# Row-padded layout for the three wide weight matrices, a shifted second hidden buffer, and a shallower activation ring

A Trainium2 kernel in raw Bass, reviewed for correctness before it was run.

## The reference

~~~python
import numpy as np
import jax
import jax.numpy as jnp
def _softmax(x, axis=-1):
    return jax.nn.softmax(x, axis=axis)
def _gelu(x):
    return jax.nn.gelu(x, approximate=True)
def _silu(x):
    return jax.nn.silu(x)
def _sigmoid(x):
    return jax.nn.sigmoid(x)
def _layernorm(x, axis=-1, eps=1e-05):
    m = jnp.mean(x, axis=axis, keepdims=True)
    v = jnp.var(x, axis=axis, keepdims=True)
    return (x - m) / jnp.sqrt(v + eps)
def _scatter_add(tgt, idx, src, axis=0):
    return tgt.at[idx].add(src)
def _segment_sum(src, seg, n):
    return jax.ops.segment_sum(src, seg, n)
kernel_name = 'mk_macaron_d1_jaxref_r4_378d84'
def setup_inputs(seed: int=0):
    np.random.seed(seed)
    _w = jnp.asarray
    def _L0_attn_setup():
        import jax, jax.numpy as jnp
        import numpy as np
        import math
        B, L, D, N2 = (8, 1024, 256, 32)
        def s4d_kernel(log_dt, log_A_real, A_imag, C_real, C_imag, length):
            dt = jnp.exp(log_dt)[:, None]
            A = -jnp.exp(log_A_real) + 1j * A_imag
            dtA = A * dt
            C = (C_real + 1j * C_imag) * (jnp.exp(dtA) - 1.0) / A
            t = jnp.arange(length, dtype=jnp.float32)
            vand = jnp.exp(dtA[:, :, None] * t)
            K = 2.0 * jnp.einsum('dn,dnl->dl', C, vand).real
            return K
        key = jax.random.key(seed)
        ks = jax.random.split(key, 6)
        x = jax.random.normal(ks[0], (B, L, D), dtype=jnp.float32)
        log_dt = jax.random.uniform(ks[1], (D,), minval=math.log(0.001), maxval=math.log(0.1)).astype(jnp.float32)
        log_A_real = jnp.log(0.5 * jnp.ones((D, N2), jnp.float32))
        A_imag = math.pi * jnp.broadcast_to(jnp.arange(N2, dtype=jnp.float32), (D, N2))
        C_real = jax.random.normal(ks[2], (D, N2), dtype=jnp.float32)
        C_imag = jax.random.normal(ks[3], (D, N2), dtype=jnp.float32)
        W = jax.random.normal(ks[4], (D, D), dtype=jnp.float32) / jnp.sqrt(jnp.float32(D))
        b = jax.random.normal(ks[5], (D,), dtype=jnp.float32) * 0.01
        return dict(x=x, log_dt=log_dt, log_A_real=log_A_real, A_imag=A_imag, C_real=C_real, C_imag=C_imag, W=W, b=b)
    _L0_attn_in = _L0_attn_setup()
    def _L0_ffn_setup():
        import jax, jax.numpy as jnp
        import numpy as np
        D_IN, D_HID = (256, 1024)
        def _ternary(key, shape):
            return jax.random.randint(key, shape, -1, 2).astype(jnp.float32)
        def _tlin(x, w, s):
            return jnp.einsum('bsi,oi->bso', x, w) * s
        key = jax.random.key(seed)
        ks = jax.random.split(key, 12)
        inv = lambda fan: 1.0 / np.sqrt(fan).astype(np.float32)
        return {'x': jax.random.normal(ks[0], (4, 512, D_IN), dtype=jnp.float32), 'w1_w': _ternary(ks[1], (D_HID, D_IN)), 'w1_s': jax.random.uniform(ks[2], (D_HID,), dtype=jnp.float32) * inv(D_IN), 'w2_w': _ternary(ks[3], (D_HID, D_IN)), 'w2_s': jax.random.uniform(ks[4], (D_HID,), dtype=jnp.float32) * inv(D_IN), 'h1_w': _ternary(ks[5], (D_HID, D_HID)), 'h1_s': jax.random.uniform(ks[6], (D_HID,), dtype=jnp.float32) * inv(D_HID), 'h2_w': _ternary(ks[7], (D_HID, D_HID)), 'h2_s': jax.random.uniform(ks[8], (D_HID,), dtype=jnp.float32) * inv(D_HID), 'w3_w': _ternary(ks[9], (D_IN, D_HID)), 'w3_s': jax.random.uniform(ks[10], (D_IN,), dtype=jnp.float32) * inv(D_HID)}
    _L0_ffn_in = _L0_ffn_setup()
    _d = {'L0_attn_x': _L0_attn_in['x'], 'L0_attn_log_dt': _L0_attn_in['log_dt'], 'L0_attn_log_A_real': _L0_attn_in['log_A_real'], 'L0_attn_A_imag': _L0_attn_in['A_imag'], 'L0_attn_C_real': _L0_attn_in['C_real'], 'L0_attn_C_imag': _L0_attn_in['C_imag'], 'L0_attn_W': _L0_attn_in['W'], 'L0_attn_b': _L0_attn_in['b'], 'L0_ffn_w1_w': _L0_ffn_in['w1_w'], 'L0_ffn_w1_s': _L0_ffn_in['w1_s'], 'L0_ffn_w2_w': _L0_ffn_in['w2_w'], 'L0_ffn_w2_s': _L0_ffn_in['w2_s'], 'L0_ffn_h1_w': _L0_ffn_in['h1_w'], 'L0_ffn_h1_s': _L0_ffn_in['h1_s'], 'L0_ffn_h2_w': _L0_ffn_in['h2_w'], 'L0_ffn_h2_s': _L0_ffn_in['h2_s'], 'L0_ffn_w3_w': _L0_ffn_in['w3_w'], 'L0_ffn_w3_s': _L0_ffn_in['w3_s']}
    _x0 = _d['L0_attn_x']
    _d['L0_attn_x'] = jax.random.normal(jax.random.fold_in(jax.random.key(seed), 1), (4, 1024, 256), dtype=_x0.dtype)
    del _x0
    return _d
def reference(L0_attn_x, L0_attn_log_dt, L0_attn_log_A_real, L0_attn_A_imag, L0_attn_C_real, L0_attn_C_imag, L0_attn_W, L0_attn_b, L0_ffn_w1_w, L0_ffn_w1_s, L0_ffn_w2_w, L0_ffn_w2_s, L0_ffn_h1_w, L0_ffn_h1_s, L0_ffn_h2_w, L0_ffn_h2_s, L0_ffn_w3_w, L0_ffn_w3_s):
    def _L0_attn_ref(x, log_dt, log_A_real, A_imag, C_real, C_imag, W, b):
        import jax, jax.numpy as jnp
        import numpy as np
        import math
        B, L, D, N2 = (8, 1024, 256, 32)
        def s4d_kernel(log_dt, log_A_real, A_imag, C_real, C_imag, length):
            dt = jnp.exp(log_dt)[:, None]
            A = -jnp.exp(log_A_real) + 1j * A_imag
            dtA = A * dt
            C = (C_real + 1j * C_imag) * (jnp.exp(dtA) - 1.0) / A
            t = jnp.arange(length, dtype=jnp.float32)
            vand = jnp.exp(dtA[:, :, None] * t)
            K = 2.0 * jnp.einsum('dn,dnl->dl', C, vand).real
            return K
        Bb, Ll, Dd = x.shape
        K = s4d_kernel(log_dt, log_A_real, A_imag, C_real, C_imag, Ll)
        n_fft = 2 * Ll
        x_t = jnp.transpose(x, (0, 2, 1))
        k_f = jnp.fft.rfft(K, n=n_fft)
        x_f = jnp.fft.rfft(x_t, n=n_fft)
        y = jnp.fft.irfft(x_f * k_f[None], n=n_fft)[:, :, :Ll]
        y = jnp.transpose(y, (0, 2, 1))
        y = jax.nn.gelu(y, approximate=False)
        return y @ W.T + b
    def _L0_ffn_ref(x, w1_w, w1_s, w2_w, w2_s, h1_w, h1_s, h2_w, h2_s, w3_w, w3_s):
        import jax, jax.numpy as jnp
        import numpy as np
        D_IN, D_HID = (256, 1024)
        def _ternary(key, shape):
            return jax.random.randint(key, shape, -1, 2).astype(jnp.float32)
        def _tlin(x, w, s):
            return jnp.einsum('bsi,oi->bso', x, w) * s
        h = jax.nn.silu(_tlin(x, w1_w, w1_s)) * _tlin(x, w2_w, w2_s)
        h = jax.nn.gelu(_tlin(h, h1_w, h1_s), approximate=False)
        h = jax.nn.gelu(_tlin(h, h2_w, h2_s), approximate=False)
        return _tlin(h, w3_w, w3_s)
    x = L0_attn_x
    x = x + 0.5 * _L0_ffn_ref(_layernorm(x, axis=-1), L0_ffn_w1_w, L0_ffn_w1_s, L0_ffn_w2_w, L0_ffn_w2_s, L0_ffn_h1_w, L0_ffn_h1_s, L0_ffn_h2_w, L0_ffn_h2_s, L0_ffn_w3_w, L0_ffn_w3_s)
    x = x + _L0_attn_ref(_layernorm(x, axis=-1), L0_attn_log_dt, L0_attn_log_A_real, L0_attn_A_imag, L0_attn_C_real, L0_attn_C_imag, L0_attn_W, L0_attn_b)
    x = x + 0.5 * _L0_ffn_ref(_layernorm(x, axis=-1), L0_ffn_w1_w, L0_ffn_w1_s, L0_ffn_w2_w, L0_ffn_w2_s, L0_ffn_h1_w, L0_ffn_h1_s, L0_ffn_h2_w, L0_ffn_h2_s, L0_ffn_w3_w, L0_ffn_w3_s)
    return x
_drawn_inputs = setup_inputs
def setup_inputs(seed=0):
    import zlib
    import numpy as np
    out = dict(_drawn_inputs(seed))
    spreads = {'L0_attn_log_A_real': (-0.6931471824645996, 0.2)}
    factors = {}
    for name, (base, spread) in spreads.items():
        noise = np.random.default_rng([zlib.crc32(name.encode()), seed]).standard_normal(out[name].shape)
        drawn = base * np.exp(spread * noise) if base else spread * noise
        out[name] = jnp.asarray(drawn.astype(out[name].dtype))
    for name, factor in factors.items():
        out[name] = (out[name] * factor).astype(out[name].dtype)
    return out
~~~

## The kernel before

This version passed the check below.

Parts that the change does not touch are left out, as marked.

~~~python
from contextlib import ExitStack
import concourse.bass as bass
import numpy as np
from concourse import mybir
ALU = mybir.AluOpType
ACT = mybir.ActivationFunctionType
F32 = mybir.dt.float32
F32R = mybir.dt.float32r
I32 = mybir.dt.int32
AX_X = mybir.AxisListType.X
P = 128
B, L, D, N2, HID = 4, 1024, 256, 32, 1024
TOK = L // 2
TILES = 2 * B
ALL = 2 * TILES
J = TOK // P
KD = D // P
KH = HID // P
EPS = 1e-5
MAGIC = 1.5 * 2.0 ** 23
TWO_PI_DOWN = float(np.nextafter(np.float32(2 * np.pi), np.float32(0)))
PI_DOWN = TWO_PI_DOWN / 2
INV_TWO_PI = float(1 / (2 * np.pi))
LOG2E, LN2_HI, LN2_LO = 1.4426950408889634, 0.693359375, -2.12194440e-4
A8 = L // P
SEEDS = 10
EXPS = SEEDS // 2
NV, NU = 8, 4
PIECE = 16
PIECES = P // PIECE
SPAN = NU * NV
CHUNK = 2048
LINE = 512
WEIGHTS = (2 * KD + 2 * KH) * HID + KH * D
N_CHUNKS = WEIGHTS // CHUNK
AHEAD = 4
FIRST = {0: slice(0, 256), 2: slice(256, 512), 4: slice(512, 1024)}
WARM_UP = 4
PER_U = 3 * KH
ACT_SLOTS = 3
FREQ = (0, 4, 2, 6, 1, 5, 3, 7)
NEG = (3, 6, 7)
C_C, C_S, C_NCI, C_CD, C_SD = 0, 8, 16, 24, 25
C_M, C_N, C_H, C_RE, C_IM, C_NRE = 26, 27, 28, 30, 31, 32
C_C4, C_S4, C_CA, C_SA = 33, 34, 35, 37
N_SMALL = 39
def groups():
    i = np.arange(P)
    return [i, 255 - i, 511 - i, 256 + i, 1023 - i, 768 + i, 512 + i, 767 - i]
def shape_constants():
    i = np.arange(P)
    two = np.pi * np.outer(2 * i + 1, i) / 256
    four = np.pi * np.outer(2 * i + 1, 2 * i + 1) / 512
    c2, s2 = np.cos(two), np.sin(two)
    s2[:, 0] = (-1.0) ** i
    tables = np.stack([c2, s2, c2.T, s2.T, np.cos(four), np.sin(four)], 1)
    f = 8 * i[:, None] + np.array(FREQ)[None, :]
    c, s = np.cos(np.pi * f / (2 * L)) / L, np.sin(np.pi * f / (2 * L)) / L
    c[0, 0], s[0, 0] = 0.5 / L, 0.0
    ci = c.copy()
    ci[0, 0] = 0.0
    cd, sd = c[:, 0].copy(), s[:, 0].copy()
    cd[0], sd[0] = 0.0, 0.5 / L
    s = s * np.array([-1.0 if b in NEG else 1.0 for b in FREQ])
# ... lines 65 to 67 left out
    eighth = [np.pi * (2 * n + 1) / 2048 for n in (i, 255 - i)]
    cols = [c, s, -ci, cd[:, None], sd[:, None],
            np.stack([2.0 * is_re, -2.0 * (1 - is_re), half == 0, half == 1, is_re, 1 - is_re, -is_re], 1),
            np.cos(quarter)[:, None], np.sin(quarter)[:, None],
            np.stack([np.cos(e) for e in eighth], 1), np.stack([np.sin(e) for e in eighth], 1)]
    return {"tables": tables, "small": np.concatenate(cols, 1), "ident": np.eye(P), "flip": np.eye(P)[::-1]}
def at_u(T, k):
    return T * PER_U + k + 1
# ... lines 76 to 105 left out
TABLES = {(2, 17): 0, (2, 19): 1, (2, 21): 2, (2, 23): 3, (3, 9): 4, (3, 11): 5, (3, 15): 6, (3, 17): 7}
FACTORS = {(2, 18): 0, (2, 20): 1, (2, 22): 2, (3, 8): 3, (3, 10): 4, (3, 14): 5, (3, 16): 6, (3, 18): 7}
MASKED = {(2, 19): 0, (2, 21): 1, (2, 23): 2, (3, 9): 3, (3, 11): 4, (3, 15): 5, (3, 17): 6, (3, 19): 7}
MULTIPLIED = {(2, 21): 0, (2, 23): 1, (3, 8): 2, (3, 11): 3, (3, 13): 4, (3, 17): 5, (3, 19): 6, (3, 21): 7}
# ... lines 110 to 118 left out
NORMS = norm_calls()
def build(nc, a, out):
    ctx = ExitStack()
    with ctx:
        def sem(name):
            return ctx.enter_context(nc.semaphore(name))
        def scratch(name, shape):
            return nc.dram_tensor(name, shape, F32, kind="Internal").ap()
        x1_d, x2_d = scratch("x1_d", (TILES * TOK, D)), scratch("x2_d", (TILES * TOK, D))
        z2_d = scratch("z2_d", (TILES * TOK, D))
        w_d = scratch("w_d", (P, WEIGHTS))
        k_d = scratch("k_d", (P, 8, 4, D))
        t_d = scratch("t_d", (P, 8 * D))
        arena_bytes = (nc.sbuf_usable_end - nc.sbuf_base - 64) // 32 * 32
        arena = ctx.enter_context(nc.sbuf_tensor("arena", [P, arena_bytes // 4], F32))
        base = (nc.sbuf_base - arena_bytes + 31) // 32 * 32
        size = lambda shape: 4 * int(np.prod(shape[1:]))
        def zone(start, *tensors):
            made = []
            for name, shape, *dt in tensors:
                made.append(nc.alloc_sbuf_tensor_at(name, shape, dt[0] if dt else F32, offset=base + start))
                start += (size(shape) + 31) // 32 * 32
            assert start <= arena_bytes - 32, (start, arena_bytes)
            return (*made, start)
        scales, small, single, LAST = zone(0, ("scales", [P, 4, KH]), ("small", [P, N_SMALL]), ("single", [P, 4]))
        LAST += (LINE - 64 - base - LAST) % LINE
        w3, FRONT = zone(LAST, ("w3", [P, KH, D], F32R))
        raw_3, _ = zone(LAST, ("raw_3", [P, KH * D]))
        flag, expo, FRONT = zone(FRONT, ("flag", [P, 1], I32), ("expo", [P, J]))
        assert (base + FRONT) % LINE == 0
        w1, w2, h1, h2, W0 = zone(FRONT, ("w1", [P, KD, HID], F32R), ("w2", [P, KD, HID], F32R),
                                  ("h1", [P, KH, HID], F32R), ("h2", [P, KH, HID], F32R))
        raws, _ = zone(FRONT, ("raws", [P, WEIGHTS - KH * D]))
        assert _ == W0
        s3, ident, flip, X0 = zone(W0, ("s3", [P, D]), ("ident", [P, P]), ("flip", [P, P]))
        assert (base + X0) % LINE == 0
        count, warm, ones = (single[:, i:i + 1] for i in range(3))
        wmax = single[:, 3:4]
        hid_a_hi, hid_a_lo, hid_b_hi, hid_b_lo, xin, act_o, gz, Z0 = zone(
            X0, ("hid_a_hi", [P, KH, TOK], F32R), ("hid_a_lo", [P, KH, TOK], F32R),
            ("hid_b_hi", [P, KH, TOK], F32R), ("hid_b_lo", [P, KH, TOK], F32R),
            ("xin", [P, J, D]), ("act_o", [P, ACT_SLOTS, TOK]), ("gz", [P, J, D]))
        HB = X0 + 2 * 4 * KH * TOK
        zf, low, _ = zone(HB, ("zf", [P, KD, TOK]), ("low", [P, CHUNK], I32))
        assert _ <= HB + 4 * KH * TOK
        gated = gz[:, :, :].rearrange("p j d -> p (j d)").rearrange("p (m n) -> p m n", m=2)
        zhi, zlo = hid_b_hi[:, 0:KD], hid_b_lo[:, 0:KD]
        zb, wb, fb, tt, ks, tables, stats, mv, vare, rstd, _ = zone(
            Z0, ("zb", [P, 8, D]), ("wb", [P, 8, D]), ("fb", [P, 8, D]), ("tt", [P, 4, D]),
            ("ks", [P, 2, 4, D]), ("tables", [P, 6, P]), ("stats", [P, J, 6]), ("mv", [P, J, 2]), ("vare", [P, J]),
            ("rstd", [P, J]))
        TAB0 = Z0 + 4 * D * (8 + 8 + 8 + 4 + 8)
        C2F, S2F, C2T, S2T, C4, S4 = range(6)
        ga = fb[:, :, :].rearrange("p u d -> p (u d)").rearrange("p (k t) -> p k t", k=KD)
        wt, bias = tt[:, 0:KD], tt[:, KD]
        par, _ = zone(TAB0, ("par", [P, 5, P]))
        tmp, ea, ek, er, et, _ = zone(
            Z0, ("tmp", [P, 21, P]), ("ea", [P, SEEDS, P]), ("ek", [P, EXPS, P]), ("er", [P, EXPS, P]),
            ("et", [P, EXPS, P]))
        vre, vim, ure, uim, ZS = zone(
            Z0, ("vre", [P, 2, P, NV]), ("vim", [P, 2, P, NV]), ("ure", [P, 2, P, NU]), ("uim", [P, 2, P, NU]))
        assert _ <= ZS
        sn, cs, x12, _ = zone(ZS, ("sn", [P, SEEDS, P]), ("cs", [P, SEEDS, P]), ("x12", [P, 2, P]))
        assert _ <= TAB0
        xt, et1, et2, _ = zone(ZS, ("xt", [P, 2, P, NU]), ("et1", [P, P, NU]), ("et2", [P, P, NU]))
        gm, tab, gr, pt, _ = zone(ZS, ("gm", [P, PIECE, 2, SPAN]), ("tab", [P, 2, PIECE, SPAN]),
                                  ("gr", [P, PIECE, SPAN]), ("pt", [P, PIECE, SPAN]))
        assert _ <= TAB0
        ct, _ = zone(TAB0, ("ct", [P, 2, P, 3]))
        kt = zb[:, :, :].rearrange("p u d -> p (u d)").rearrange("p (g r j a) -> p g r j a", g=4, j=2, a=A8)
        ps = ctx.enter_context(nc.psum_tensor("ps", [P, 8, 512], F32))
        s_w = {c: sem(f"s_w{c}") for c in range(2, N_CHUNKS)}
        s_first = [sem(f"s_first{n}") for n in range(len(FIRST))]
        s_x0, s_blank, s_zj, s_ztj, s_zfj = (sem(n) for n in ("s_x0", "s_blank", "s_zj", "s_ztj", "s_zfj"))
        s_ident, s_const, s_par, s_taps, s_tab = (sem(n) for n in ("s_ident", "s_const", "s_par", "s_taps", "s_tab"))
        s_placed, s_raw_d, s_raw, s_scales, s_ahead = (sem(n) for n in (
            "s_placed", "s_raw_d", "s_raw", "s_scales", "s_ahead"))
        s_one, s_low, s_wmax, s_wsum, s_flag, s_s3 = (sem(n) for n in (
            "s_one", "s_low", "s_wmax", "s_wsum", "s_flag", "s_s3"))
        s_step, s_arg, s_fun, s_seed, s_copied, s_units, s_tabled, s_turned, s_factor, s_masked = (sem(n) for n in (
            "s_step", "s_arg", "s_fun", "s_seed", "s_copied", "s_units", "s_tabled", "s_turned", "s_factor", "s_masked"))
# ... lines 200 to 202 left out
        s_half = sem("s_half")
        s_zt, s_zhi, s_zlo, s_u, s_act, s_gate, s_ghi, s_glo, s_hi, s_split, s_o, s_upd, s_x = (sem(n) for n in (
            "s_zt", "s_zhi", "s_zlo", "s_u", "s_act", "s_gate", "s_ghi", "s_glo", "s_hi", "s_split", "s_o", "s_upd",
            "s_x"))
        s_zb, s_dv, s_r4, s_rb, s_ef, s_cpe, s_xe, s_ei, s_sce, s_uvp = (sem(n) for n in (
            "s_zb", "s_dv", "s_r4", "s_rb", "s_ef", "s_cpe", "s_xe", "s_ei", "s_sce", "s_uvp"))
        s_of, s_cpo, s_ab, s_oi, s_sco, s_inv, s_yt, s_tr, s_g, s_pj, s_x2, s_x2st = (sem(n) for n in (
            "s_of", "s_cpo", "s_ab", "s_oi", "s_sco", "s_inv", "s_yt", "s_tr", "s_g", "s_pj", "s_x2", "s_x2st"))
        s_prod, s_pre, s_preo, s_wt, s_xc, s_bias = (sem(n) for n in (
            "s_prod", "s_pre", "s_preo", "s_wt", "s_xc", "s_bias"))
        s_mir, s_l1k, s_turn, s_kfin = (sem(n) for n in ("s_mir", "s_l1k", "s_turn", "s_kfin"))
        s_ksl = [sem("s_ksl0"), sem("s_ksl1")]
        s_kst = [sem("s_kst0"), sem("s_kst1")]
        block = ctx.enter_context(nc.Block())
        def turned(i):
            return ks[:, i % 2] if i < 6 else tt[:, :, :] if i == 6 else fb[:, 0:4]
        def bank(i, n=1):
            return ps[:, i:i + n, :].rearrange("p a b -> p (a b)")
        def units(i):
            return ps[:, i, :].rearrange("p (u d) -> p u d", u=2)
        def rows(dram, tile):
            return dram[tile * TOK:(tile + 1) * TOK, :].rearrange("(j p) d -> p j d", p=P)
        def chunk(c):
            return slice(c * CHUNK, (c + 1) * CHUNK)
        def raw(c):
            return raws[:, chunk(c)] if c < N_CHUNKS - 1 else raw_3[:, :]
        def place(c):
            at = c * CHUNK
            for t in (w1, w2, h1, h2, w3):
                flat = t[:, :, :].rearrange("p k n -> p (k n)")
                n = flat.shape[1]
                if at < n:
                    return flat[:, at:at + CHUNK]
                at -= n
        @block.sync
        def _(sp):
            def load_weights(first, last):
                for c in range(first, last):
                    sp.dma_start(raw(c), a["weights"][:, chunk(c)]).then_inc(s_w[c], 16)
            by_columns = lambda t: t[:, 0:2 * CHUNK].rearrange("p (k n) -> p k n", n=HID)
            sp.dma_start(gz[:, 0:2], rows(a["x"], 0)[:, 0:2]).then_inc(s_x0, 16)
            sp.dma_start(gz[:, 2:4], rows(a["x"], 0)[:, 2:4]).then_inc(s_xg, 16)
            sp.dma_start(ident[:, :], a["ident"]).then_inc(s_ident, 16)
            for n, cols in enumerate(FIRST.values()):
                if n == 2:
                    sp.dma_start(scales[:, :, :], a["scales"]).then_inc(s_scales, 16)
                sp.dma_start(by_columns(raws)[:, :, cols], by_columns(a["weights"])[:, :, cols]).then_inc(s_first[n], 16)
            sp.dma_start(s3[:, :], a["w3_s"]).then_inc(s_const, 16)
            sp.dma_start(small[:, :], a["small"]).then_inc(s_const, 16)
            load_weights(2, N_CHUNKS)
            sp.dma_start(par[:, :, :], a["s4d"]).then_inc(s_par, 16)
            sp.dma_start(xin[:, :, :], rows(a["x"], 0)).then_inc(s_xr, 16)
            sp.dma_start(flip[:, :], a["flip"]).then_inc(s_taps, 16)
            sp.wait_ge(s_flag, 1)
            with sp.If(sp.value_load(flag[0:1, 0:1], min_val=0, max_val=0xFFF * P) != 0):
                sp.dma_start(w_d, a["weights"]).then_inc(s_raw_d, 16)
                sp.wait_ge(s_raw_d, 16)
                sp.wait_ge(s_placed, N_CHUNKS)
                sp.wait_ge(s_ahead, AHEAD)
                at = 0
                for t in (w1, w2, h1, h2, w3):
                    flat = t[:, :, :].rearrange("p k n -> p (k n)")
                    sp.dma_start(flat.bitcast(F32), w_d[:, at:at + flat.shape[1]]).then_inc(s_raw, 16)
                    at += flat.shape[1]
                sp.wait_ge(s_raw, 16 * 5)
            def store_x(T):
                sp.wait_ge(s_x, T + 1)
                sp.dma_start(rows(x1_d if T < TILES else out, T % TILES), xin[:, :, :]).then_inc(s_xst, 16)
            def source(T):
                return rows(a["x"] if T < TILES else x2_d, T % TILES)
            def load_next(T):
                if T + 1 < ALL:
                    if T + 1 >= TILES and T % 2 == 1:
                        sp.wait_ge(s_x2st, 32 * ((T + 1 - TILES) // 2 + 1))
                    sp.wait_ge(s_glo, at_gate(T, KH - 1))
                    sp.dma_start(gz[:, :, :], source(T + 1)).then_inc(s_xg, 16)
            def load_residual(T):
                if 1 <= T <= TILES:
                    sp.wait_ge(s_z2, T)
                    sp.dma_start(rows(z2_d, T - 1), xin[:, :, :]).then_inc(s_z2st, 16)
                    sp.wait_ge(s_z2st, 16 * T)
                elif T > TILES:
                    sp.wait_ge(s_xst, 16 * T)
                if T:
                    sp.dma_start(xin[:, :, :], source(T)).then_inc(s_xr, 16)
            def store_taps(i):
                sp.wait_ge(s_kfin, i + 1)
                sp.dma_start(k_d[:, i], turned(i)).then_inc(s_kst[i % 2], 16)
# ... lines 291 to 358 left out
            for j in range(J):
                sp.wait_ge(s_x, ALL + j)
                sp.dma_start(rows(out, TILES - 1)[:, j], xin[:, j]).then_inc(s_xst, 16)
            sp.wait_ge(s_xst, 16 * (ALL - 1 + J))
        @block.gpsimd
        def _(pool):
            G = nc.gpsimd
# ... lines 366 to 405 left out
        def _(act):
            A = nc.scalar.activation
            def hidden(T, k, func, scale):
                if k < KH:
                    act.wait_ge(s_half, at_gate(T, k))
                else:
                    act.wait_ge(s_u, at_u(T, k))
                if k < ACT_SLOTS:
                    if T:
                        act.wait_ge(s_split, at_split(T - 1, k + PER_U - ACT_SLOTS))
                elif k - ACT_SLOTS < KH:
                    act.wait_ge(s_gate, at_gate(T, k - ACT_SLOTS))
                else:
                    act.wait_ge(s_split, at_split(T, k - ACT_SLOTS))
                source = 2 * (k % 2) if k < KH else k % 4
                A(act_o[:, k % ACT_SLOTS], bank(source), func, scale=scale).then_inc(s_act, 1)
            def load_table(func):
                A(warm[:, :], scales[:, 0, 0:1], func)
            def gated_high(T, m):
                act.wait_ge(s_gate, at_gate(T, m))
                A(hid_a_hi[:, m], gated[:, m % 2], ACT.Copy).then_inc(s_ghi, 1)
            def z_high(T):
                act.wait_ge(s_zt, T)
                A(zhi.rearrange("p k n -> p (k n)"), bank(0, 2), ACT.Copy).then_inc(s_zhi, 1)
            def z_first():
                for j in range(J):
                    act.wait_ge(s_ztj, j + 1)
                    A(zf[:, :, j * P:(j + 1) * P], ps[:, j, 0:KD * P].rearrange("p (k t) -> p k t", k=KD),
                      ACT.Copy).then_inc(s_zfj, 1)
            def sines():
# ... lines 436 to 442 left out
            def prepare(T, k):
# ... lines 444 to 463 left out
                if T == 2 and k == 10:
                    act.wait_ge(s_tabled, 1)
                    act.wait_ge(s_units, 1)
                    act.wait_ge(s_copied, 10)
                    A(xt[:, 0], uim[:, 0], ACT.Copy, scale=small[:, C_NRE:C_NRE + 1])
                    A(xt[:, 1], ure[:, 0], ACT.Copy, scale=small[:, C_RE:C_RE + 1]).then_inc(s_turned, 1)
                if (T, k) in MASKED:
                    n = MASKED[T, k]
# ... lines 472 to 474 left out
                    for j in range(2):
                        last = A(gm[:, :, j], gr[:, :, :], ACT.Copy, scale=small[:, C_H + j:C_H + j + 1])
                    last.then_inc(s_masked, 1)
            def copy_even(c):
# ... lines 479 to 490 left out
            def scale_odd(c):
# ... lines 492 to 494 left out
                A(fb[:, 0:2], units(7), ACT.Copy, scale=small[:, C_S4:C_S4 + 1])
                A(fb[:, 2:4], units(6), ACT.Copy, scale=small[:, C_S4:C_S4 + 1]).then_inc(s_sco, 1)
            def gelus(c):
                act.wait_ge(s_tr, c)
# ... lines 499 to 533 left out
            def round_weights(c):
                act.wait_ge(s_low, max(c, 1))
                A(place(c), raw(c), ACT.Copy).then_inc(s_placed, 1)
            act.wait_ge(s_one, 1)
            A(warm[:, :], ones[:, :], ACT.Silu)
# ... lines 539 to 568 left out
        def _(dve):
            V = nc.vector
# ... lines 571 to 907 left out
            def gather_odd_again():
                marked()
                both = lambda t: t.rearrange("p (g u) d -> p g (u d)", u=2)
                x = both(wb[:, :, :])
                o = both(fb[:, :, :])
# ... lines 913 to 997 left out
                        inverse_even_again(first)
                if second:
                    if k == 8:
                        products(second, 4)
                        products(second, 5)
                    if k in (9, 10):
                        products(second, k - 3)
                    if k == 11:
                        gather_odd(second)
                    if k == 12:
                        gather_odd_again()
                    if k == 15:
                        inverse_odd(second)
                    if k in (16, 17):
                        unrotate(k - 16)
                    if k == 18:
                        join(second)
                    if k == 19:
                        join_again()
            def check_weights(c):
                if c > 1:
                    dve.wait_ge(s_w[c], 16)
                words = raw(c).bitcast(I32)
                if c == 1:
                    V.tensor_tensor(low[:, :], raw(0).bitcast(I32), words, ALU.bitwise_or).then_inc(s_low, 1)
                else:
                    dve.wait_ge(s_low, c - 1)
                    V.tensor_tensor(low[:, :], low[:, :], words, ALU.bitwise_or).then_inc(s_low, 1)
            def weigh_bits():
                done = N_CHUNKS - 1
                for n in (CHUNK // 2, CHUNK // 4):
                    dve.wait_ge(s_low, done)
                    V.tensor_tensor(low[:, 0:n], low[:, 0:n], low[:, n:2 * n], ALU.bitwise_or).then_inc(s_low, 1)
                    done += 1
                part = low[:, 0:CHUNK // 4]
                dve.wait_ge(s_low, done)
                V.tensor_scalar(part, part, 0xFFF, None, ALU.bitwise_and).then_inc(s_low, 1)
                dve.wait_ge(s_low, done + 1)
                V.tensor_reduce(wmax[:, 0:1], part, AX_X, ALU.max).then_inc(s_wmax, 1)
            def gate(T, m):
                dve.wait_ge(s_act, at_u(T, m))
                dve.wait_ge(s_u, at_u(T, m))
                if m >= 2:
                    dve.wait_ge(s_glo, at_gate(T, m - 2))
                elif T:
                    dve.wait_ge(s_x, T)
                V.scalar_tensor_tensor(gated[:, m % 2], bank(2 * (m % 2) + 1), scales[:, 1, m:m + 1],
                                       act_o[:, m % ACT_SLOTS], ALU.mult, ALU.mult).then_inc(s_gate, 1)
            def gated_low(T, m):
                dve.wait_ge(s_ghi, at_gate(T, m))
                V.tensor_tensor(hid_a_lo[:, m], gated[:, m % 2], hid_a_hi[:, m].bitcast(F32),
                                ALU.subtract).then_inc(s_glo, 1)
            def split(T, k):
                hi, lo = (hid_b_hi, hid_b_lo) if k < 2 * KH else (hid_a_hi, hid_a_lo)
                source = act_o[:, k % ACT_SLOTS]
                dve.wait_ge(s_act, at_u(T, k))
                V.tensor_copy(hi[:, k % KH], source).then_inc(s_hi, 1)
# ... lines 1055 to 1060 left out
            def arrived(j):
                if j == 0:
                    dve.wait_ge(s_x0, 16)
                if j == 2:
                    dve.wait_ge(s_xg, 16)
            V.memset(act_o[:, 0], 0.0).then_inc(s_blank, 1)
            norm_begin(gz, "first", 0, arrived)
            dve.wait_ge(s_rstd, 1)
            for j in range(J):
                V.tensor_scalar(gz[:, j], gz[:, j], mv[:, j, 0:1], rstd[:, j:j + 1], ALU.subtract,
                                ALU.mult).then_inc(s_zj, 1)
            for n in range(len(FIRST)):
                dve.wait_ge(s_first[n], 16)
            check_weights(1)
            for T in range(ALL):
# ... lines 1076 to 1111 left out
                if T < ALL - 1:
                    dve.wait_ge(s_o, T + 1)
                    V.tensor_tensor(gz[:, :, :], bank(2, 2).rearrange("p (j d) -> p j d", j=J),
                                    s3[:, :].unsqueeze(1).to_broadcast([P, J, D]), ALU.mult).then_inc(s_upd, 1)
                    dve.wait_ge(s_upd, T + 1)
                    dve.wait_ge(s_xr, 16 * (T + 1))
                    V.tensor_tensor(xin[:, :, :], xin[:, :, :], gz[:, :, :], ALU.add).then_inc(s_x, 1)
            dve.wait_ge(s_xr, 16 * ALL)
            for j in range(J):
                dve.wait_ge(s_o, ALL + j)
                V.tensor_tensor(gz[:, j], ps[:, 4 + j, 0:D], s3[:, :], ALU.mult).then_inc(s_upd, 1)
                dve.wait_ge(s_upd, ALL + j)
                V.tensor_tensor(xin[:, j], xin[:, j], gz[:, j], ALU.add).then_inc(s_x, 1)
        @block.tensor
        def _(pe):
            MM = nc.tensor.matmul
            def transpose_z(T):
                pe.wait_ge(s_z, T)
                for k in range(KD):
                    for j in range(J):
                        last = nc.tensor.transpose(ps[:, k, j * P:(j + 1) * P], gz[:, j, k * P:(k + 1) * P],
                                                   ident[:, :])
                last.then_inc(s_zt, 1)
            def transpose_first():
                for j in range(J):
                    pe.wait_ge(s_zj, j + 1)
                    for k in range(KD):
                        last = nc.tensor.transpose(ps[:, j, k * P:(k + 1) * P], gz[:, j, k * P:(k + 1) * P],
                                                   ident[:, :])
                    last.then_inc(s_ztj, 1)
            def warm_up():
                pe.wait_ge(s_blank, 1)
                for _ in range(WARM_UP):
                    MM(bank(7), act_o[:, 0, 0:P], act_o[:, 0], start=True, stop=True)
            def product(o, weight, cols, act_, n, dt, after=None):
                for k in range(n):
                    if after:
                        after(k)
                    for i, part in enumerate(act_):
                        last = MM(o, weight[:, k, cols].bitcast(dt), part[:, k].bitcast(dt),
                                  start=(k == 0 and i == 0), stop=(k == n - 1 and i == len(act_) - 1))
                return last
            def layer_one(T, m, dt):
                if T == 0 and m in FIRST:
                    pe.wait_ge(s_first[list(FIRST).index(m)], 16)
                if m == 0:
                    if T:
                        pe.wait_ge(s_zhi, T)
                        pe.wait_ge(s_zlo, T)
                    else:
                        pe.wait_ge(s_zfj, J)
                elif m == 1:
                    if T:
                        pe.wait_ge(s_upd, T)
                else:
                    pe.wait_ge(s_act, at_u(T, m - 2))
                cols, o = slice(m * P, (m + 1) * P), 2 * (m % 2)
                z_parts = (zhi, zlo) if T else (zf[:, :, :],)
                first = lambda c: raw(c).rearrange("p (k n) -> p k n", k=KD)
                product(bank(o), w1 if T else first(0), cols, z_parts, KD, dt).then_inc(s_half, 1)
                if m >= 2:
                    pe.wait_ge(s_gate, at_gate(T, m - 2))
                product(bank(o + 1), w2 if T else first(1), cols, z_parts, KD, dt).then_inc(s_u, 1)
            def of_hidden(k):
                weight, source = (h1, (hid_a_hi, hid_a_lo)) if k < 2 * KH else (h2, (hid_b_hi, hid_b_lo))
                return weight, slice(k % KH * P, (k % KH + 1) * P), source
            def hidden(T, k, dt):
                if k < KH + 4:
                    pe.wait_ge(s_gate, at_gate(T, KH - 2 + (k - KH) // 2))
                else:
                    pe.wait_ge(s_act, at_u(T, k - 4))
                ready = None
                if k == KH:
                    ready = lambda kk: pe.wait_ge(s_glo, at_gate(T, kk))
                if k == 2 * KH:
                    ready = lambda kk: pe.wait_ge(s_split, at_split(T, KH + kk))
                weight, cols, source = of_hidden(k)
                product(bank(k % 4), weight, cols, source, KH, dt, ready).then_inc(s_u, 1)
            def sum_bits():
                pe.wait_ge(s_one, 1)
                pe.wait_ge(s_wmax, 1)
                MM(ps[0:1, 4, 0:1], wmax, ones[:, :], start=True, stop=True).then_inc(s_wsum, 1)
            def hidden_ahead(k):
                pe.wait_ge(s_gate, at_gate(0, KH - 2 + (k - KH) // 2))
                weight, cols, (hi, lo) = of_hidden(k)
                for kk in range(KH):
                    if k == KH:
# ... lines 1199 to 1201 left out
                    if k == KH + AHEAD - 1 and kk == KH - 2:
                        sum_bits()
                    MM(bank(k % 4), weight[:, kk, cols], hi[:, kk], start=kk == 0, stop=False)
                    if kk < KH - 1:
                        MM(bank(k % 4), weight[:, kk, cols], lo[:, kk], start=False, stop=False)
            def hidden_end(k, done):
                weight, cols, (hi, lo) = of_hidden(k)
                MM(bank(k % 4), weight[:, KH - 1, cols], lo[:, KH - 1], start=False, stop=True).then_inc(done, 1)
            def layer_three(T, dt):
                pe.wait_ge(s_act, at_u(T, PER_U - 1))
                for j in range(J):
                    o = ps[:, 2 + j // 2, (j % 2) * D:(j % 2 + 1) * D]
                    for k in range(KH):
                        if j == 0:
                            pe.wait_ge(s_split, at_split(T, 2 * KH + k))
                        for i, part in enumerate((hid_a_hi, hid_a_lo)):
                            last = MM(o, part[:, k, j * P:(j + 1) * P].bitcast(dt), w3[:, k].bitcast(dt),
                                      start=(k == 0 and i == 0), stop=(k == KH - 1 and i == 1))
                last.then_inc(s_o, 1)
            def layer_three_last(dt):
                T = ALL - 1
                pe.wait_ge(s_x2, B)
                def steps_of(j, first, last_):
                    for k in range(first, last_):
                        pe.wait_ge(s_split, at_split(T, 2 * KH + k))
                        for i, part in enumerate((hid_a_hi, hid_a_lo)):
                            last = MM(ps[:, 4 + j, 0:D], part[:, k, j * P:(j + 1) * P].bitcast(dt), w3[:, k].bitcast(dt),
                                      start=(k == 0 and i == 0), stop=(k == KH - 1 and i == 1))
                    return last
# ... lines 1231 to 1234 left out
            def multiply_taps(n):
                pe.wait_ge(s_masked, n + 1)
                for i in range(PIECE):
                    r, g = divmod(n * PIECE + i, 4)
                    width = 2 * SPAN
                    at = r % 8 * width
                    last = MM(ps[SPAN * g:SPAN * (g + 1), 4 + r // 8, at:at + width], tab[:, n % 2, i],
                              gm[:, i].rearrange("p j a -> p (j a)"), start=True, stop=True)
                last.then_inc(s_tap, 1)
            def mirror_taps():
# ... lines 1245 to 1249 left out
                last.then_inc(s_mir, 1)
            def flat(x):
                return x.rearrange("p u d -> p (u d)")
            def quarters(o, sine, cosine, x, done):
# ... lines 1254 to 1257 left out
            def whole(o, table_, x, done=None):
                last = MM(bank(o), tables[:, table_], flat(x), start=True, stop=True)
                if done:
                    last.then_inc(done, 1)
# ... lines 1262 to 1292 left out
            def transpose_y(c):
                pe.wait_ge(s_yt, c)
                for k in range(KD):
                    for u in range(8):
                        last = nc.tensor.transpose(ps[:, 4 + 2 * k + u // 4, (u % 4) * P:(u % 4 + 1) * P],
                                                   zb[:, u, k * P:(k + 1) * P], ident[:, :])
                last.then_inc(s_tr, 1)
            def project(c):
                pe.wait_ge(s_g, c)
                pe.wait_ge(s_wt, 32 * c)
                for u in range(8):
                    o = ps[:, 4 + u // 2, (u % 2) * D:(u % 2 + 1) * D]
                    for k in range(KD):
                        last = MM(o, ga[:, k, u * P:(u + 1) * P], wt[:, k], start=(k == 0), stop=(k == KD - 1))
                last.then_inc(s_pj, 1)
            def spectral(T, k):
# ... lines 1309 to 1323 left out
            def feed_forward(dt, made):
                for T in range(ALL):
# ... lines 1326 to 1329 left out
                    for k in range(KH if T else KH + made, PER_U):
                        if T == 0 and k == 2 * KH:
                            pe.wait_ge(s_placed, N_CHUNKS)
                        if (T, k) in MULTIPLIED:
                            multiply_taps(MULTIPLIED[T, k])
# ... lines 1335 to 1359 left out
            with pe.Else():
                for k in range(KH, KH + AHEAD):
                    hidden_end(k, s_ahead)
                pe.wait_ge(s_raw, 16 * 5)
                feed_forward(F32, 0)
def spectrum_at(i):
    return slice(2 * i, 2 * i + 2) if i < 4 else slice(2 * (i - 4), 2 * (i - 4) + 2)
NAMES = {"x": (TILES * TOK, D), "weights": (P, WEIGHTS), "scales": (P, 4, KH), "w3_s": (P, D),
         "s4d": (P, 5, P), "proj": (P, KD, D), "bias": (P, D), "tables": (P, 6, P),
         "small": (P, N_SMALL), "ident": (P, P), "flip": (P, P)}
def blocks(m):
    return m.reshape(-1, P, m.shape[-1]).transpose(1, 0, 2)
def kernel(**inputs):
    import concourse.bacc as _bacc
    from concourse.bass_utils import run_bass_kernel_spmd as _run
    g = {k: np.asarray(v) for k, v in inputs.items()}
    f = lambda n: g["L0_ffn_" + n]
    s = lambda n: g["L0_attn_" + n]
    order = np.concatenate(groups())
    lay = {"x": s("x")[:, order].reshape(TILES * TOK, D)}
    lay["weights"] = np.concatenate([blocks(f(n).T).reshape(P, -1) for n in ("w1_w", "w2_w", "h1_w", "h2_w", "w3_w")], 1)
    lay["scales"] = np.stack([f(n).reshape(KH, P).T for n in ("w1_s", "w2_s", "h1_s", "h2_s")], 1)
    lay["w3_s"] = np.broadcast_to(f("w3_s"), (P, D))
    rows_ = lambda m: np.broadcast_to(m.reshape(2, 1, P, N2).transpose(0, 1, 3, 2), (2, 2, N2, P)).reshape(P, P)
    ldt = np.broadcast_to(s("log_dt")[:, None], (D, N2))
    lay["s4d"] = np.stack([rows_(m) for m in (ldt, s("log_A_real"), s("A_imag"), s("C_real"), s("C_imag"))], 1)
    lay["proj"] = blocks(s("W").T)
    lay["bias"] = np.broadcast_to(s("b"), (P, D))
    for name, m in shape_constants().items():
        lay[name] = m.astype(np.float32)
    nc = _bacc.Bacc("TRN2", target_bir_lowering=False, num_devices=1)
    arrays, a = {}, {}
    for name, shape in NAMES.items():
        arrays[f"in_{name}"] = np.ascontiguousarray(lay[name]).reshape(shape)
        a[name] = nc.dram_tensor(f"in_{name}", shape, F32, kind="ExternalInput").ap()
    out = nc.dram_tensor("out_x", (TILES * TOK, D), F32, kind="ExternalOutput").ap()
# ... lines 1396 to 1402 left out
~~~

## The change

The change gives each row of h1, h2 and w3 a padding of 16 words and moves hid_b by the same 64 bytes, so that rows no longer start at a common large power-of-two pitch. The weights become sliced views of padded tensors. Loading, bit-checking, rounding and the fp32 fallback reload all address them as rows instead of flat chunks. The activation ring goes from three slots to two to pay for the space.

~~~diff
--- before.py
+++ after.py
@@ -36,9 +36,10 @@
 AHEAD = 4
 FIRST = {0: slice(0, 256), 2: slice(256, 512), 4: slice(512, 1024)}
 WARM_UP = 4
 PER_U = 3 * KH
-ACT_SLOTS = 3
+ACT_SLOTS = 2
+SKEW = 16
 FREQ = (0, 4, 2, 6, 1, 5, 3, 7)
 NEG = (3, 6, 7)
 C_C, C_S, C_NCI, C_CD, C_SD = 0, 8, 16, 24, 25
 C_M, C_N, C_H, C_RE, C_IM, C_NRE = 26, 27, 28, 30, 31, 32
@@ -139,27 +140,26 @@
                 made.append(nc.alloc_sbuf_tensor_at(name, shape, dt[0] if dt else F32, offset=base + start))
                 start += (size(shape) + 31) // 32 * 32
             assert start <= arena_bytes - 32, (start, arena_bytes)
             return (*made, start)
-        scales, small, single, LAST = zone(0, ("scales", [P, 4, KH]), ("small", [P, N_SMALL]), ("single", [P, 4]))
-        LAST += (LINE - 64 - base - LAST) % LINE
-        w3, FRONT = zone(LAST, ("w3", [P, KH, D], F32R))
-        raw_3, _ = zone(LAST, ("raw_3", [P, KH * D]))
+        shapes = {"w1": (KD, HID, 0), "w2": (KD, HID, 0), "h1": (KH, HID, SKEW), "h2": (KH, HID, SKEW), "w3": (KH, D, SKEW)}
+        scales, small, single, FRONT = zone(0, ("scales", [P, 4, KH]), ("small", [P, N_SMALL]), ("single", [P, 4]))
         flag, expo, FRONT = zone(FRONT, ("flag", [P, 1], I32), ("expo", [P, J]))
-        assert (base + FRONT) % LINE == 0
-        w1, w2, h1, h2, W0 = zone(FRONT, ("w1", [P, KD, HID], F32R), ("w2", [P, KD, HID], F32R),
-                                  ("h1", [P, KH, HID], F32R), ("h2", [P, KH, HID], F32R))
-        raws, _ = zone(FRONT, ("raws", [P, WEIGHTS - KH * D]))
+        FRONT += (-base - FRONT) % LINE
+        *padded, W0 = zone(FRONT, *((n, [P, k, w + skew], F32R) for n, (k, w, skew) in shapes.items()))
+        *padded_raw, _ = zone(FRONT, *((n + "_raw", [P, k, w + skew]) for n, (k, w, skew) in shapes.items()))
+        w1, w2, h1, h2, w3 = (t[:, :, 0:w] for t, (k, w, skew) in zip(padded, shapes.values()))
+        r1, r2, rh1, rh2, r3 = (t[:, :, 0:w] for t, (k, w, skew) in zip(padded_raw, shapes.values()))
         assert _ == W0
+        r12, _ = zone(FRONT, ("r12", [P, 2 * KD, HID]))
         s3, ident, flip, X0 = zone(W0, ("s3", [P, D]), ("ident", [P, P]), ("flip", [P, P]))
         assert (base + X0) % LINE == 0
         count, warm, ones = (single[:, i:i + 1] for i in range(3))
         wmax = single[:, 3:4]
-        hid_a_hi, hid_a_lo, hid_b_hi, hid_b_lo, xin, act_o, gz, Z0 = zone(
-            X0, ("hid_a_hi", [P, KH, TOK], F32R), ("hid_a_lo", [P, KH, TOK], F32R),
-            ("hid_b_hi", [P, KH, TOK], F32R), ("hid_b_lo", [P, KH, TOK], F32R),
-            ("xin", [P, J, D]), ("act_o", [P, ACT_SLOTS, TOK]), ("gz", [P, J, D]))
-        HB = X0 + 2 * 4 * KH * TOK
+        hid_a_hi, hid_a_lo, HB = zone(X0, ("hid_a_hi", [P, KH, TOK], F32R), ("hid_a_lo", [P, KH, TOK], F32R))
+        HB += 4 * SKEW
+        hid_b_hi, hid_b_lo, xin, act_o, gz, Z0 = zone(
+            HB, ("hid_b_hi", [P, KH, TOK], F32R), ("hid_b_lo", [P, KH, TOK], F32R), ("xin", [P, J, D]), ("act_o", [P, ACT_SLOTS, TOK]), ("gz", [P, J, D]))
         zf, low, _ = zone(HB, ("zf", [P, KD, TOK]), ("low", [P, CHUNK], I32))
         assert _ <= HB + 4 * KH * TOK
         gated = gz[:, :, :].rearrange("p j d -> p (j d)").rearrange("p (m n) -> p m n", m=2)
         zhi, zlo = hid_b_hi[:, 0:KD], hid_b_lo[:, 0:KD]
@@ -223,31 +223,34 @@
         def rows(dram, tile):
             return dram[tile * TOK:(tile + 1) * TOK, :].rearrange("(j p) d -> p j d", p=P)
         def chunk(c):
             return slice(c * CHUNK, (c + 1) * CHUNK)
+        def of_chunk(c, matrices):
+            for t in matrices:
+                n = t.shape[1] * t.shape[2] // CHUNK
+                if c < n:
+                    at = t.shape[1] // n
+                    return t[:, at * c:at * (c + 1)]
+                c -= n
         def raw(c):
-            return raws[:, chunk(c)] if c < N_CHUNKS - 1 else raw_3[:, :]
+            return of_chunk(c, (r1, r2, rh1, rh2, r3))
+        def by_rows(flat, c):
+            return flat.rearrange("p (k n) -> p k n", k=raw(c).shape[1])
         def place(c):
-            at = c * CHUNK
-            for t in (w1, w2, h1, h2, w3):
-                flat = t[:, :, :].rearrange("p k n -> p (k n)")
-                n = flat.shape[1]
-                if at < n:
-                    return flat[:, at:at + CHUNK]
-                at -= n
+            return of_chunk(c, (w1, w2, h1, h2, w3))
         @block.sync
         def _(sp):
             def load_weights(first, last):
                 for c in range(first, last):
-                    sp.dma_start(raw(c), a["weights"][:, chunk(c)]).then_inc(s_w[c], 16)
+                    sp.dma_start(raw(c), by_rows(a["weights"][:, chunk(c)], c)).then_inc(s_w[c], 16)
             by_columns = lambda t: t[:, 0:2 * CHUNK].rearrange("p (k n) -> p k n", n=HID)
             sp.dma_start(gz[:, 0:2], rows(a["x"], 0)[:, 0:2]).then_inc(s_x0, 16)
             sp.dma_start(gz[:, 2:4], rows(a["x"], 0)[:, 2:4]).then_inc(s_xg, 16)
             sp.dma_start(ident[:, :], a["ident"]).then_inc(s_ident, 16)
             for n, cols in enumerate(FIRST.values()):
                 if n == 2:
                     sp.dma_start(scales[:, :, :], a["scales"]).then_inc(s_scales, 16)
-                sp.dma_start(by_columns(raws)[:, :, cols], by_columns(a["weights"])[:, :, cols]).then_inc(s_first[n], 16)
+                sp.dma_start(r12[:, :, cols], by_columns(a["weights"])[:, :, cols]).then_inc(s_first[n], 16)
             sp.dma_start(s3[:, :], a["w3_s"]).then_inc(s_const, 16)
             sp.dma_start(small[:, :], a["small"]).then_inc(s_const, 16)
             load_weights(2, N_CHUNKS)
             sp.dma_start(par[:, :, :], a["s4d"]).then_inc(s_par, 16)
@@ -260,11 +263,12 @@
                 sp.wait_ge(s_placed, N_CHUNKS)
                 sp.wait_ge(s_ahead, AHEAD)
                 at = 0
                 for t in (w1, w2, h1, h2, w3):
-                    flat = t[:, :, :].rearrange("p k n -> p (k n)")
-                    sp.dma_start(flat.bitcast(F32), w_d[:, at:at + flat.shape[1]]).then_inc(s_raw, 16)
-                    at += flat.shape[1]
+                    n = t.shape[1] * t.shape[2]
+                    sp.dma_start(t.bitcast(F32), w_d[:, at:at + n].rearrange("p (k n) -> p k n", k=t.shape[1])).then_inc(
+                        s_raw, 16)
+                    at += n
                 sp.wait_ge(s_raw, 16 * 5)
             def store_x(T):
                 sp.wait_ge(s_x, T + 1)
                 sp.dma_start(rows(x1_d if T < TILES else out, T % TILES), xin[:, :, :]).then_inc(s_xst, 16)
@@ -1018,12 +1022,12 @@
                 if c > 1:
                     dve.wait_ge(s_w[c], 16)
                 words = raw(c).bitcast(I32)
                 if c == 1:
-                    V.tensor_tensor(low[:, :], raw(0).bitcast(I32), words, ALU.bitwise_or).then_inc(s_low, 1)
+                    V.tensor_tensor(by_rows(low[:, :], 0), raw(0).bitcast(I32), words, ALU.bitwise_or).then_inc(s_low, 1)
                 else:
                     dve.wait_ge(s_low, c - 1)
-                    V.tensor_tensor(low[:, :], low[:, :], words, ALU.bitwise_or).then_inc(s_low, 1)
+                    V.tensor_tensor(by_rows(low[:, :], c), by_rows(low[:, :], c), words, ALU.bitwise_or).then_inc(s_low, 1)
             def weigh_bits():
                 done = N_CHUNKS - 1
                 for n in (CHUNK // 2, CHUNK // 4):
                     dve.wait_ge(s_low, done)
@@ -1166,9 +1170,9 @@
                 else:
                     pe.wait_ge(s_act, at_u(T, m - 2))
                 cols, o = slice(m * P, (m + 1) * P), 2 * (m % 2)
                 z_parts = (zhi, zlo) if T else (zf[:, :, :],)
-                first = lambda c: raw(c).rearrange("p (k n) -> p k n", k=KD)
+                first = lambda c: raw(c)
                 product(bank(o), w1 if T else first(0), cols, z_parts, KD, dt).then_inc(s_half, 1)
                 if m >= 2:
                     pe.wait_ge(s_gate, at_gate(T, m - 2))
                 product(bank(o + 1), w2 if T else first(1), cols, z_parts, KD, dt).then_inc(s_u, 1)
~~~

## The check

The check is the build for the chip, then a run in the instruction-level simulator with its race detector on. The run must end, and the outputs must be finite and agree with the reference within bounds. The ways it can end:

A. it passes
B. a data race: two accesses to the same memory (SBUF, PSUM or DRAM) that nothing orders, a PSUM bank conflict among them
C. a semaphore race: a wait that different increments can meet, or an increment or clear that is not ordered with a wait and can change what the wait sees
D. deadlock or hang: instructions wait on each other for ever, whether the build finds the cycle, the simulator stops, or the run times out
E. NaN or inf turns up in an output or on the way
F. wrong values: finite, but they differ from the reference by more than the check allows
G. a read of memory that was never written or still holds another tile's data, or an access out of bounds
H. the build refuses the kernel: no space, an operand or instruction that the hardware rules do not allow, or a check of the builder such as low-precision accumulation
I. the chip stops the program with an error

## The review, before the run

**Space.** `FRONT` is the first 512-aligned offset at or after 384, and the old front was that value plus 8192.
- The padding adds 8·16·4 = 512 bytes to each of three matrices, and hid_b moves by 64. The dropped slot returns 2048.
- The arena end therefore falls by 448 bytes, and the old one fitted.
- h1 and h2 take 33280 bytes (65·512) and w3 takes 8704 (17·512), so `assert (base + X0) % LINE == 0` holds.
- The zones hung on Z0 and TAB0 keep their relative sizes and asserts.

**Aliases.**
- `padded` and `padded_raw` use the same shapes from the same start, so `assert _ == W0` holds and rounding stays in place.
- w1 and w2 have skew 0 and 8192 bytes each. `r12` at FRONT therefore covers exactly r1 followed by r2, and the `FIRST` column loads land where `raw(0)` and `raw(1)` read.
- `HB` is shifted before both the hid_b zone and the `zf`/`low` zone. The overlay is still 4096 + 8192 ≤ 16384 bytes, on the same hid_b rows as before.

**Chunk mapping.** `of_chunk` gives n = 1, 1, 4, 4, 1, which is 11 = N_CHUNKS.
- Chunks 2–5 are row pairs of h1, 6–9 row pairs of h2, and 10 is all eight rows of w3.
- `by_rows` splits the DRAM chunk and `low` with k = 2, or k = 8 for w3. This matches `blocks(...)`, which lays out k outer and n inner.
- Check 1 writes all 2048 words of `low` before any later read.
- The reload in the `If` branch advances by 2048, 2048, 8192, 8192, 2048, which sums to WEIGHTS. It still makes five increments against `16 * 5`.

**Padding never read.** Matmuls take `weight[:, k, cols]` with cols inside 0:1024, or `w3[:, k]` of width 256. The OR and Copy instructions run on the sliced views. No NaN from unwritten words enters.

**Operand shapes.** Activation, `tensor_tensor` and DMA operands become [P, 2, 1024] or [P, 8, 256] with a row step, and [P, 8, 1024] for h1 and h2 in the reload. Each has one partition dimension and two free ones, shapes agree on both sides, and starts are 4-byte aligned. Indexing an AP again is already done with `zhi`. `bitcast` changes between types of equal size.

**Activation ring.** PER_U = 24 is a multiple of 2, so slot numbers stay consistent across tiles.
- Slot k % 2 was last used by k−2, and `hidden` waits for exactly that consumer.
- k = 2..9 wait for gate 0..7, and k = 10..23 wait for split 8..21.
- In the next tile, k = 0 and 1 wait for split 22 and 23 of the tile before.
- Every new wait is at least as late as the old one, so no ordering is lost. The `warm_up` read of slot 0 still precedes the first write through `s_half`.

**Deadlock, the least trusted place.** Act now runs at most two units ahead of VectorE.
- Gate phase: `hidden(T,k)` needs gate k−2, which needs `s_glo` of k−4, which needs Act's `gated_high(k−4)`. That holds if `gated_high` trails `hidden` by at most three units.
- PE needs activation k−4 for a bank, and `hidden(T,16)` needs split 15, which needs activation 15, which needs split 13. There is no cycle.
- Side work would break only if VectorE, before `split(j)`, waited for Act work placed after `hidden(j+2)`.
- The visible tables do not do this. MASKED 0 on Act at (2,19) feeds MULTIPLIED 0 on PE at (2,21), whose `s_tap` would free the table slot reused at (2,21). The later entries keep similar spacing, for example (3,9), (3,11), (3,11) and (3,15), (3,17), (3,17).
- At T = 0, `hidden(0,2)` newly waits for gate 0. VectorE reaches that gate after input loads, normalisation and `check_weights(1)`, none of which visibly needs later Act work.
- The spectral waits and both main loops are partly out of view, so some doubt stays.

**Numerics and PSUM.** Operands, accumulation order and banks are unchanged.

Chances: A 0.79, B 0.04, C 0.01, D 0.07, E 0.01, F 0.03, G 0.02, H 0.03, I 0.00.
Forecast: A

## The result

The version read memory that it had not written, or went out of bounds.

~~~text
RuntimeError: Attempt to read data for sbuf tensor w1_raw_59 (id: 17) accessed memory that's potentially conflicting with
  - r12_64 (line 140, 
~~~

## The repair

A later version passed the same check. Against the failing version:

~~~diff
--- before.py
+++ after.py
@@ -140,23 +140,23 @@
                 made.append(nc.alloc_sbuf_tensor_at(name, shape, dt[0] if dt else F32, offset=base + start))
                 start += (size(shape) + 31) // 32 * 32
             assert start <= arena_bytes - 32, (start, arena_bytes)
             return (*made, start)
         shapes = {"w1": (KD, HID, 0), "w2": (KD, HID, 0), "h1": (KH, HID, SKEW), "h2": (KH, HID, SKEW), "w3": (KH, D, SKEW)}
         scales, small, single, FRONT = zone(0, ("scales", [P, 4, KH]), ("small", [P, N_SMALL]), ("single", [P, 4]))
         flag, expo, FRONT = zone(FRONT, ("flag", [P, 1], I32), ("expo", [P, J]))
         FRONT += (-base - FRONT) % LINE
         *padded, W0 = zone(FRONT, *((n, [P, k, w + skew], F32R) for n, (k, w, skew) in shapes.items()))
-        *padded_raw, _ = zone(FRONT, *((n + "_raw", [P, k, w + skew]) for n, (k, w, skew) in shapes.items()))
+        r12, rh1, rh2, r3, _ = zone(
+            FRONT, ("raw_12", [P, 2 * KD, HID]), ("raw_h1", [P, KH, HID + SKEW]), ("raw_h2", [P, KH, HID + SKEW]),
+            ("raw_w3", [P, KH, D + SKEW]))
         w1, w2, h1, h2, w3 = (t[:, :, 0:w] for t, (k, w, skew) in zip(padded, shapes.values()))
-        r1, r2, rh1, rh2, r3 = (t[:, :, 0:w] for t, (k, w, skew) in zip(padded_raw, shapes.values()))
         assert _ == W0
-        r12, _ = zone(FRONT, ("r12", [P, 2 * KD, HID]))
         s3, ident, flip, X0 = zone(W0, ("s3", [P, D]), ("ident", [P, P]), ("flip", [P, P]))
         assert (base + X0) % LINE == 0
         count, warm, ones = (single[:, i:i + 1] for i in range(3))
         wmax = single[:, 3:4]
         hid_a_hi, hid_a_lo, HB = zone(X0, ("hid_a_hi", [P, KH, TOK], F32R), ("hid_a_lo", [P, KH, TOK], F32R))
         HB += 4 * SKEW
         hid_b_hi, hid_b_lo, xin, act_o, gz, Z0 = zone(
             HB, ("hid_b_hi", [P, KH, TOK], F32R), ("hid_b_lo", [P, KH, TOK], F32R), ("xin", [P, J, D]), ("act_o", [P, ACT_SLOTS, TOK]), ("gz", [P, J, D]))
         zf, low, _ = zone(HB, ("zf", [P, KD, TOK]), ("low", [P, CHUNK], I32))
@@ -226,19 +226,19 @@
             return slice(c * CHUNK, (c + 1) * CHUNK)
         def of_chunk(c, matrices):
             for t in matrices:
                 n = t.shape[1] * t.shape[2] // CHUNK
                 if c < n:
                     at = t.shape[1] // n
                     return t[:, at * c:at * (c + 1)]
                 c -= n
         def raw(c):
-            return of_chunk(c, (r1, r2, rh1, rh2, r3))
+            return of_chunk(c, (r12[:, :, :], rh1[:, :, 0:HID], rh2[:, :, 0:HID], r3[:, :, 0:D]))
         def by_rows(flat, c):
             return flat.rearrange("p (k n) -> p k n", k=raw(c).shape[1])
         def place(c):
             return of_chunk(c, (w1, w2, h1, h2, w3))
         @block.sync
         def _(sp):
             def load_weights(first, last):
                 for c in range(first, last):
                     sp.dma_start(raw(c), by_rows(a["weights"][:, chunk(c)], c)).then_inc(s_w[c], 16)
~~~

## Which parts matter

Each of these was run through the same check:

- only the part of the repair at lines 235 to 235 (from `return of_chunk(c, (r1, r2, rh1, rh2, r3))`) of the failing version: passed the check

## Why

The fault is a split of names over the same bytes. The failing version allocates the unrounded weights as five tensors:

`*padded_raw, _ = zone(FRONT, *((n + "_raw", [P, k, w + skew]) for n, (k, w, skew) in shapes.items()))`

It then lays a sixth tensor over the first two:

`r12, _ = zone(FRONT, ("r12", [P, 2 * KD, HID]))`

The column loads of w1 and w2 write through the sixth:

`sp.dma_start(r12[:, :, cols], by_columns(a["weights"])[:, :, cols]).then_inc(s_first[n], 16)`

Every reader of chunks 0 and 1 goes through `raw(c)`, which returns `of_chunk(c, (r1, r2, rh1, rh2, r3))`. Chunk 0 is therefore a view of `w1_raw` and chunk 1 a view of `w2_raw`. No line shown writes either tensor, since `load_weights(2, N_CHUNKS)` starts at chunk 2.

The addresses agree exactly. `w1_raw` and `w2_raw` have skew 0 and 2·1024·4 = 8192 bytes each. `r12` is 4·1024·4 = 16384 bytes from the same FRONT. When a reader passes its `s_first` wait, the bytes are right, but they were written as `r12`. The simulator refuses most reads of bytes that still belong to another tile, and these two reads are among them. The message says this: a read for `w1_raw_59` meets memory "potentially conflicting with" `r12_64`. Its "line 140" is the `alloc_sbuf_tensor_at` line in `zone`.

Two places can make that first read. One is `first(0)` in `layer_one` on the tensor engine, after `s_first[0]` and `s_zfj`. The other is `raw(0).bitcast(I32)` in `check_weights(1)` on VectorE, after all three `s_first` waits. The cut-off message does not say which was refused. `w2_raw` has the same mismatch.

Chunks 2 to 10 are not affected. They are loaded through `raw(c)` and read through `raw(c)`, so writer and reader use one tensor. The kernel before kept the same rule for chunks 0 and 1: it loaded through `by_columns(raws)` and read through `raws[:, chunk(c)]`.

The line of the repair that matters is

`return of_chunk(c, (r12[:, :, :], rh1[:, :, 0:HID], rh2[:, :, 0:HID], r3[:, :, 0:D]))`

On `r12`, `of_chunk` computes n = 4·1024/2048 = 2 and at = 4/2 = 2. Chunk 0 becomes `r12[:, 0:2]` and chunk 1 `r12[:, 2:4]`, the same bytes as before under the name that wrote them. The run with this line alone passed. In that version `rh1`, `rh2` and `r3` are already sliced, so the second slicing changes nothing.

The other hunk puts `raw_12` into the raw zone and drops `r1`, `r2` and the separate `r12` zone. It is not needed for the check. The one-line run still allocates `r12` over `w1_raw` and `w2_raw` and passes. Overlapping allocation is therefore not what is refused; the read through a name that did not write the bytes is. The hunk removes two names that nothing should use.

The repair moves no data, address, wait or value. It removes the mismatch of names, and by the code there was no wrong data beneath it to cure. The same run clears the two-slot activation ring, the padded rows and the shifted hid_b in this check, because it keeps them all.

## On a chip

By the code, no harm on a chip: `r12` covers exactly the bytes of `w1_raw` and `w2_raw`, and the `s_first` waits order the loads before the reads. The Trainium skill's "SBUF — State Buffer" page describes an operand as a start address with steps and counts, so a tensor's name does not reach the instruction and only the checker objects. No run on a chip is shown.

## The review in hindsight

The review forecast A and gave G 0.02. It stood on the exact spot under "Aliases": "`r12` at FRONT therefore covers exactly r1 followed by r2, and the `FIRST` column loads land where `raw(0)` and `raw(1)` read." The address arithmetic is right. The unchecked assumption is that equal addresses suffice, although the check also follows which tensor's bytes are being read.

Listing the writing and reading name for each chunk would have shown the fault. Chunks 0 and 1 are written by `sp.dma_start(r12[:, :, cols], ...)` and read as `r1` and `r2`, which no line shown writes. Chunks 2 to 10 use `raw(c)` on both sides. The removed lines gave the contrast, since `by_columns(raws)` and `raws[:, chunk(c)]` were one tensor.

The review's sentence on `padded` and `padded_raw` treats that overlay the same way, by span alone. It passed in the one-line run for a further reason: `A(place(c), raw(c), ACT.Copy)` writes through the rounded name before anything reads through it, though some of the waits that order this are in lines left out.

"Deadlock, the least trusted place" drew the most attention. The one-line run kept the two-slot ring and passed, so the conclusion there held up.

## What to carry to other kernels

When a change lays several named tensors over the same SBUF bytes, list for each byte range the name that last wrote it and the name that reads it; the simulator refuses most reads where they differ, even if the addresses agree. Overlap alone was not refused in the one-line run, but accesses through overlapping names, at least one of them a write, still have to be ordered, for example by a wait or an explicit drain. Where a load and its readers need different shapes, take slices or rearranged views of one tensor instead of allocating a second over it.
